# A change to a kernel

A Trainium2 kernel in raw Bass. Each change is traced through the code before it is run; then its result is given, and at the end why.

## The inputs

From the reference program:

~~~python
kernel_name = 'mk_adaln_attn_ffn_d1_seqx_r4_7770c5'
~~~

The reference program's inputs, by name, type and shape:

~~~text
x: float32 [2, 1024, 256]
fside_Bx2_0: float32 [2, 2]
condB_angle: float32 [2]
condB_zX: float32 [2]
condB_zY: float32 [2]
condB_zR: float32 [2]
L0_attn_WQ: float32 [256, 256]
L0_attn_bQ: float32 [256]
L0_attn_WK: float32 [256, 256]
L0_attn_bK: float32 [256]
L0_attn_WV: float32 [256, 256]
L0_attn_bV: float32 [256]
L0_attn_WO: float32 [16, 256]
L0_attn_bO: float32 [256]
L0_ffn_W_router: float32 [256, 8]
L0_ffn_b_router: float32 [8]
L0_ffn_W1: float32 [8, 256, 1024]
L0_ffn_b1: float32 [8, 1024]
L0_ffn_W2: float32 [8, 1024, 256]
L0_ffn_b2: float32 [8, 256]
~~~

## The kernel

This version passes the check below. Parts that the changes do not touch are left out, as marked.

~~~python
from contextlib import ExitStack
import concourse.bass as bass
import numpy as np
from concourse import mybir
ALU = mybir.AluOpType
ACT = mybir.ActivationFunctionType
AX_X = mybir.AxisListType.X
F32 = mybir.dt.float32
BF16 = mybir.dt.bfloat16
I32 = mybir.dt.int32
P = 128
NB, S, D = 2, 1024, 256
H, DH = 16, 16
E, FF = 8, 1024
SB = S // P
NBLK = NB * SB
DC = D // P
# ... lines 18 to 28 left out
PADW = 400
# ... lines 30 to 32 left out
KX = (D - 1) / S
KY = (S - 1) / D
SLOT_TILES = 2 * NB * S // P + E - 1
REGION = NB * S
HG = 4
NG = H // HG
# ... lines 39 to 47 stand in the diff
PART_SLOTS = 4
PROJ_BATCH = QK_CHUNKS + SB // 2
PROJECTION_WORDS = NB * S // P * H * (DH + 1) + 2 * 512 + PART_SLOTS * 3 * 256
ARENA = 37632
NEG = -1.0e30
CONST_PARTS = [("sheared", JB), ("row", SB), ("identity", P), ("mask_qk", P), ("mask_kq", P), ("before", P),
               ("lap_mid", P), ("lap_first", P), ("lap_last", P), ("lap_prev", P), ("lap_next", P),
               ("experts", E), ("tiles", SLOT_TILES), ("column", D), ("ones", P)]
CONST_AT, CONST_W = {}, 0
# ... lines 57 to 59 left out
def constants():
# ... lines 61 to 63 left out
    first, last = second.copy(), second.copy()
    first[1, 0] = 2
# ... lines 66 to 68 left out
    part = {
# ... lines 70 to 82 left out
class Steps:
    def __init__(self, eng, sem, base=0, hold=None):
        self.eng, self.sem, self.base, self.n = eng, sem, base, 0
        self.hold = hold or eng.wait_ge
    def mark(self, ins):
        ins.then_inc(self.sem, 1)
        self.n += 1
    def wait(self):
        self.hold(self.sem, self.base + self.n)
    def do(self, ins):
        self.mark(ins)
        self.wait()
def build(nc, x, shift, angle, zx, zy, zr, wq, bq, wk, bk, wv, bv, wo, bo, wr, br, w1, b1, w2, b2, consts, out):
    ctx = ExitStack()
    with ctx:
        def sb(name, shape, dt=F32):
            return ctx.enter_context(nc.sbuf_tensor(name, shape, dt))
        def sem(name):
            return ctx.enter_context(nc.semaphore(name))
        def dram(name, shape, dt=F32):
            return nc.dram_tensor(name, shape, dt, kind="Internal").ap()
# ... lines 104 to 113 left out
        def const(name):
            at, width = CONST_AT[name]
            return cst[:, at:at + width]
        ident = const("identity")
# ... lines 118 to 134 left out
        x1 = sb("x1", [P, NBLK, D])
# ... lines 136 to 139 left out
        ident_b = sb("ident_b", [P, P], BF16)
        mask_qk = sb("mask_qk", [P, P], BF16)
        mask_kq = sb("mask_kq", [P, P], BF16)
# ... lines 143 to 163 left out
        arena = sb("arena", [P, ARENA])
        def region(first=0):
            at = [first]
            def tile(shape, dt=F32):
                n = int(np.prod(shape))
                words = n if dt != BF16 else (n + 1) // 2
                flat = arena[:, at[0]:at[0] + words]
                at[0] += words
                assert at[0] <= ARENA, at[0]
                if dt != F32:
                    flat = flat.bitcast(dt)
                names = [f"a{i}" for i in range(len(shape))]
                if len(shape) == 1:
                    return flat
                return flat.rearrange(f"p ({' '.join(names)}) -> p {' '.join(names)}",
                                      **{n_: k for n_, k in zip(names, shape)})
            return tile
# ... lines 181 to 194 left out
        tile = region(ARENA - PROJECTION_WORDS)
        v_all = tile([NB, SB, H, DH + 1])
        resid = [tile([512]) for u in range(2)]
# ... lines 198 to 209 stand in the diff
        z = tile([NB, SB, DH + 1])
        z_t = tile([S])
        max_parts = region(ARENA - PROJECTION_WORDS - 2 * HG * SB)([2, HG * SB])
        du_t = [z_t[:, u * 512:(u + 1) * 512].rearrange("p (r c q) -> p r c q", r=2, c=DC) for u in range(2)]
        tile = region()
        w1_all = tile([E, DC, FF])
        x_tile = tile([D])
        x_t = tile([DC, P])
# ... lines 218 to 225 left out
        psum = ctx.enter_context(nc.psum_tensor("psum", [P, 8, 512], F32))
        banks = [psum[:, i] for i in range(8)]
# ... lines 228 to 258 left out
        stack_in = sem("stack_in")
        v_ready = sem("v_ready")
        v_group_ready = sem("v_group_ready")
        scored = sem("scored")
        exp_done = sem("exp_done")
        pv_done = sem("pv_done")
        max_scored = sem("max_scored")
        max_read = sem("max_read")
        max_steps = sem("max_steps")
        neg_ready = sem("neg_ready")
        neg_parted = sem("neg_parted")
        neg_in = sem("neg_in")
        o_read = sem("o_read")
        z_turned = sem("z_turned")
        o_normed = sem("o_normed")
        x1_ready = sem("x1_ready")
        norm_steps = sem("norm_steps")
        v_cleared = sem("v_cleared")
        pairs_cleared = sem("pairs_cleared")
        experts_in = sem("experts_in")
# ... lines 279 to 305 left out
        def warp_stages(eng):
# ... lines 307 to 315 left out
            with eng.Fori(0, SB // 4) as it:
                for i in range(2):
                    n = JB + 1 + i
                    yield "strip", 1, it * 2 + (i + 1), it * 2 + n, n % 2, it + n // 2
                    yield "taps", 0, it * 2 + i
            yield "project", 0
            with eng.Fori(SB // 2, SB) as it:
                yield "taps", 1, it
                yield "maxima", 0, it - SB // 2
# ... lines 325 to 382 stand in the diff
                for j in range(QK_CHUNKS):
                    kind, c, half = j // (2 * DC), j // 2 % DC, j % 2
                    sp.wait_ge(parts_ready, b * QK_CHUNKS + j + 1)
                    u = j % PART_SLOTS
                    sp.dma_start(qk_parts[kind, :, b * D + c * P:b * D + (c + 1) * P, half * 512:(half + 1) * 512]
# ... lines 388 to 390 left out
            def load_stack(n, g):
                if not isinstance(n, int) or n:
                    sp.wait_ge(stack_in, n * STACK_IN)
                for i, pair in enumerate(PRODUCTS):
                    for kind in range(2):
                        sp.dma_start(
                            stacks[i * DH:(i + 1) * DH, bass.ds(g, 1), kind].squeeze(1),
                            qk_parts[kind, pair[kind], bass.ds(n * (HG * DH), HG * DH)]
                            .rearrange("(h d) s -> d h s", h=HG)).then_inc(stack_in, 16)
# ... lines 400 to 403 left out
            for b in range(NB):
                sp.dma_start(padded_v[b, PAD_Y:PAD_Y + S, PAD_X:PAD_X + D], x[b]).then_inc(padded_done, 16)
# ... lines 406 to 417 left out
            for stage, b, *at in warp_stages(sp):
                if stage == "strip":
                    q, n, u, turn = at
# ... lines 421 to 439 left out
            def clear_pairs(part):
                rows = E * REGION // NG
# ... lines 442 to 444 left out
            def load_w1(e):
                sp.dma_start(w1_all[:, bass.ds(e, 1)].squeeze(1),
                             w1[bass.ds(e, 1)].squeeze(0).rearrange("(c p) f -> p c f", p=P)).then_inc(experts_in, 16)
            def load_w2(e):
                sp.dma_start(w2_all[:, e], w2[e].rearrange("(c p) d -> p c d", p=P)).then_inc(experts_in, 16)
# ... lines 450 to 474 stand in the diff
            for e in range(E - 4):
                load_w2(e)
            sp.wait_ge(slots_ready, NB)
# ... lines 478 to 480 left out
            def load_tile(t):
                sp.wait_ge(x_turned, t + 1)
                row = sp.value_load(tile_row[0:1, bass.ds(t, 1)], min_val=0, max_val=E * REGION - P)
                sp.dma_start(x_tile, pairs_x[bass.ds(row, P), :]).then_inc(x_in, 16)
            def load_home(t):
# ... lines 486 to 488 left out
                sp.dma_start(home_col[:], pair_home[bass.ds(row, P), :]).then_inc(home_in, 16)
# ... lines 490 to 512 left out
        def pool_hold(semaphore, value):
            nc.gpsimd.wait_ge(semaphore, value)
            nc.gpsimd.sem_inc(pool_held, 1)
# ... lines 516 to 567 left out
        def _(pool):
# ... lines 569 to 572 left out
            for stage, b, *at in warp_stages(pool):
                if stage == "strip":
                    q, n, u, turn = at
# ... lines 576 to 581 left out
                elif stage == "taps":
                    pair, = at
# ... lines 584 to 607 left out
                    with pool.If(beyond > 0):
                        for u in range(2):
                            steep_block(pool, b, pair * 2 + u, u, it)
            pool.wait_ge(xwT_done, NBLK + 2)
            g_ = nc.gpsimd
            g_.memset(v_group, 0.0).then_inc(v_cleared, 1)
            pool.wait_ge(v_cleared, 2)
            g_.memset(stacks[KROWS:KROWS + 3, :, 1], 1.0).then_inc(v_cleared, 1)
# ... lines 616 to 625 stand in the diff
                    for k in range(2):
                        g_.indirect_dma_start(pairs_x, bass.IndirectOffsetOnAxis(ap=x_index[:, k, i:i + 1], axis=0),
                                              du[:, i], None).then_inc(scattered, 16)
                for i in range(b * SB, (b + 1) * SB):
                    for k in range(2):
                        g_.indirect_dma_start(pair_home, bass.IndirectOffsetOnAxis(ap=x_index[:, k, i:i + 1], axis=0),
# ... lines 632 to 636 left out
            pool.wait_ge(pairs_cleared, 16 * (NG + 1))
# ... lines 638 to 645 left out
        def _(act):
# ... lines 647 to 661 left out
            for stage, b, *at in warp_stages(act):
                if stage == "strip":
                    q, n, u, turn = at
                    act.wait_ge(strip_stored[u], turn * 48 + 48)
                    for g in range(3):
                        k, half = g // 2, g % 2
# ... lines 668 to 672 left out
                elif stage == "taps":
                    pair, = at
                    steps = Steps(act, act_hats, pair * 4)
                    for u in range(2):
                        blk = pair * 2 + u
                        act.wait_ge(taps_landed[u], pair * 160 + 160)
# ... lines 679 to 688 left out
                        for ax in range(2):
                            h = hats[u][:, ax]
                            ins = nc.scalar.activation(h[:, 1], h[:, 3], ACT.Relu, bias=const("ones")[:, 0:1],
                                                       scale=-1.0)
                        ins.then_inc(hats_ready, 1)
                    for u in range(2):
                        blk = pair * 2 + u
                        act.wait_ge(warp_turned, blk + 1)
                        nc.scalar.activation(xwT[:, :, bass.ds(blk * P, P)],
                                             banks[6 + u][:, 0:D].rearrange("p (c q) -> p c q", c=DC),
                                             ACT.Copy).then_inc(xwT_done, 1)
                elif stage == "project":
                    act.wait_ge(weights_in, 16 * N_WEIGHTS)
                    for j in range(QK_CHUNKS):
                        kind, c, n = j // (2 * DC), j // 2 % DC, b * QK_CHUNKS + j
                        act.wait_ge(projected, b * PROJ_BATCH + j + 1)
                        if n >= PART_SLOTS:
# ... lines 706 to 741 stand in the diff
            def hidden(t):
                act.wait_ge(h_turned, t + 1)
                e = act.value_load(tile_expert[0:1, bass.ds(t, 1)], min_val=0, max_val=E - 1)
                for f in range(FC):
                    ins = nc.scalar.activation(hidden_t[:, f], banks[3 + f // 4][:, (f % 4) * P:(f % 4 + 1) * P],
# ... lines 747 to 752 left out
        def _(pe):
            pe.wait_ge(consts_in, 48)
            t_ = nc.tensor
            def chunk(bank, g, h, r):
                qb, kc, keys = chunk_of(r)
                head = bass.ds(h, 1)
                diagonal = qb // 4 == kc
                ins = t_.matmul(bank[:, 0:keys],
                                stacks[0:KROWS, bass.ds(g, 1), 0, head, qb * P:(qb + 1) * P].squeeze(1).squeeze(1),
                                stacks[0:KROWS, bass.ds(g, 1), 1, head, kc * 512:kc * 512 + keys].squeeze(1).squeeze(1),
                                start=True, stop=not diagonal)
                if diagonal:
                    at_ = qb * P - kc * 512
                    ins = t_.matmul(bank[:, at_:at_ + P], ident_b[:], mask_qk[:], start=False, stop=True)
                return ins
            def project_qk(bank, b, j):
                kind, c, half = j // (2 * DC), j // 2 % DC, j % 2
# ... lines 770 to 781 left out
            for stage, b, *at in warp_stages(pe):
                if stage == "strip":
                    q, n, u, turn = at
                    pe.wait_ge(band_landed[u], turn * 16 + 16)
                    for g in range(6):
                        k, half = g // 2, g % 2
# ... lines 788 to 792 left out
                        for r in range(4):
                            at_ = (4 * half + r) * PADW + x0
# ... lines 795 to 805 left out
                elif stage == "maxima":
                    h, = at
                    pe.wait_ge(stack_in, STACK_IN)
                    pe.wait_ge(masks_set, 3)
                    for r in range(CHUNKS // HG):
                        pe.wait_ge(max_read, h * (CHUNKS // HG) + (2 if r < 6 else r - 3))
                        chunk(banks[r % 6], 0, h, r).then_inc(max_scored, 1)
                elif stage == "project":
# ... lines 814 to 817 left out
                    if b:
                        pe.wait_ge(max_read, CHUNKS + 2)
                    for j in range(QK_CHUNKS):
                        project_qk(banks[j], b, j).then_inc(projected, 1)
                    for j in range(SB // 2):
                        pe.wait_ge(proj_read, b * QK_CHUNKS + j + 1)
                        project_v(banks[j], b, j).then_inc(projected, 1)
                    pe.wait_ge(proj_read, (b + 1) * QK_CHUNKS)
# ... lines 826 to 855 stand in the diff
                                        start=True, stop=True)
                elif what == "lap":
                    if last:
                        read("attend", min(i + 1, SB // 2 - 1))
# ... lines 860 to 869 left out
                elif what == "turn_du":
                    read("lap", i)
                    for m in range(2 * DC):
                        r, c = m // DC, m % DC
                        rows = du[:, b * SB + 2 * i + r]
# ... lines 875 to 881 left out
                elif what == "rank":
                    pe.wait_ge(chosen_ready, b + 1)
                    own = chosen[:, b * SB * E:(b + 1) * SB * E]
                    t_.matmul(bank[:, 0:SB * E], const("before"), own, start=True, stop=True)
                    ins = t_.matmul(bank[:, SB * E:2 * SB * E], const("ones"), own, start=True, stop=True)
# ... lines 887 to 943 stand in the diff
                    ins = t_.transpose(banks[2][:, c * P:(c + 1) * P], x_tile[:, c * P:(c + 1) * P], ident)
                ins.then_inc(x_turned, 1)
# ... lines 946 to 981 left out
            last = SLOT_TILES - 1
# ... lines 983 to 987 left out
        def _(dve):
# ... lines 989 to 1066 left out
            def rows_of(b):
# ... lines 1068 to 1101 left out
                dve.sem_inc(index_ready, 1)
# ... lines 1103 to 1117 left out
            dve.sem_inc(strips_turned, 12)
            dve.sem_inc(index_ready, 1)
            dve.sem_inc(strip_act, 3)
            dve.sem_inc(strip_dve, 3)
# ... lines 1122 to 1135 stand in the diff
            def what_it_leaves(b, j):
                kind, c, n = j // (2 * DC), j // 2 % DC, b * QK_CHUNKS + j
                dve.wait_ge(first_parts, n + 1)
# ... lines 1139 to 1150 left out
            def largest(bank, h, r):
                qb, kc, keys = chunk_of(r)
                return v.reduce_max(max_parts[:, kc, bass.ds(h * SB + qb, 1)], bank[:, 0:keys], AX_X)
            steps.do(v.memset(max_parts, -3.0e38))
            for stage, b, *at in warp_stages(dve):
                if stage == "strip":
                    q, n, u, turn = at
                    dve.wait_ge(strip_stored[u], turn * 48 + 48)
                    for g in range(3, 6):
                        k, half = g // 2, g % 2
                        w = XBLOCKS[k][1]
                        dve.wait_ge(strips_turned, n * 6 + g + 13)
                        v.tensor_copy(strip[u][0:w, k, 4 * half:4 * half + 4],
                                      banks[g][0:w, :].rearrange("p (r q) -> p r q", r=4)).then_inc(strip_dve, 1)
# ... lines 1165 to 1175 left out
                elif stage == "taps":
                    pair, = at
                    st = Steps(dve, warp_dve, pair * 10)
# ... lines 1179 to 1190 left out
                elif stage == "maxima":
                    h, = at
                    for r in range(CHUNKS // HG):
                        dve.wait_ge(max_scored, h * (CHUNKS // HG) + r + 1)
                        largest(banks[r % 6], h, r).then_inc(max_read, 1)
                elif stage == "project":
# ... lines 1197 to 1216 left out
                    dve.sem_inc(v_ready, 1)
            dve.wait_ge(xwT_done, NBLK + 2)
            steps.do(v.memset(z, 0.0))
            dve.wait_ge(max_read, CHUNKS + 2)
            lg, hot_1, hot_2, cand, both, pos = (rt[:, i] for i in range(6))
# ... lines 1222 to 1240 stand in the diff
                    v.tensor_copy(nr, bank[0:HG * SB, 0:P]).then_inc(max_read, 1)
                    dve.wait_ge(max_read, use + 3)
                    if not isinstance(n, int) or n:
                        dve.wait_ge(neg_in, n * 48)
                    st.do(v.tensor_copy(parts_[:, 0], nr))
                    st.do(v.tensor_tensor(nr, nr, parts_[:, 0], ALU.subtract))
# ... lines 1247 to 1272 stand in the diff
                        dve.sem_inc(x1_ready, SB)
                elif what == "lap":
                    rows = du[:, b * SB + 2 * i:b * SB + 2 * i + 2]
                    v.scalar_tensor_tensor(out=rows, in0=bank.rearrange("p (i d) -> p i d", i=2),
                                           scalar=z_cols[:, 1, b:b + 1], in1=rows, op0=ALU.mult,
                                           op1=ALU.add).then_inc(max_read, 1)
                elif what == "turn_du":
                    v.tensor_copy(du_t[i % 2].rearrange("p r c q -> p (r c q)"), bank).then_inc(max_read, 1)
                elif what == "logits":
                    v.tensor_tensor(lg[:, b * SB + 2 * i:b * SB + 2 * i + 2],
                                    bank[:, 0:2 * E].rearrange("p (i e) -> p i e", e=E),
                                    br_row[:].unsqueeze(1).broadcast_to([P, 2, E]), ALU.add).then_inc(max_read, 1)
                    if i == SB // 2 - 1:
                        dve.wait_ge(max_read, use + 3)
                        choose(b)
                elif what == "rank":
                    place(b, bank)
                    dve.sem_inc(max_read, 1)
                    dve.sem_inc(slots_ready, 1)
                elif what == "turn_b1":
                    v.tensor_copy(b1_cols.rearrange("p e f -> p (e f)"), bank[:, 0:E * FC]).then_inc(max_read, 1)
# ... lines 1294 to 1302 left out
            def choose(b):
# ... lines 1304 to 1319 left out
                dve.sem_inc(chosen_ready, 1)
            def place(b, bank):
# ... lines 1322 to 1324 left out
                before, cand_, idx_ = cand[:, own], cand[:, own], route[:, 6, own]
# ... lines 1326 to 1329 left out
                steps.do(v.tensor_tensor(pos[:, own], rank, before, ALU.add))
                stt(both[:, own], const("experts").unsqueeze(1).broadcast_to([P, SB, E]), float(REGION), pos[:, own],
                    ALU.mult, ALU.add)
                for k, hot in enumerate((hot_1, hot_2)):
                    tt(cand_, hot[:, own], both[:, own], ALU.mult)
# ... lines 1335 to 1349 stand in the diff
            ts(ex[:, 0], ex[:, 0], float(P - 1), ALU.add, 1.0 / P, ALU.mult)
            floor(ex[:, 1], ex[:, 0], ex_i[:], ex[:, 2])
            steps.do(v.tensor_copy(ex[:, 3], ex[:, 1]))
            for e in range(1, E):
                tt(ex[:, 3, e:e + 1], ex[:, 3, e - 1:e], ex[:, 3, e:e + 1], ALU.add)
            dve.wait_ge(pairs_cleared, 16 * (NG + 1))
# ... lines 1356 to 1367 left out
            dve.sem_inc(tiles_ready, 1)
# ... lines 1369 to 1373 left out
            def x_out(t):
                dve.wait_ge(x_turned, t + 2)
                v.tensor_copy(x_t, banks[2][:, 0:D].rearrange("p (c q) -> p c q", c=DC)).then_inc(x_t_ready, 1)
            def h_out(t):
                dve.wait_ge(h_made, t + 1)
                v.tensor_copy(h_tile.rearrange("p (a q) -> p a q", a=2), psum[:, 0:2]).then_inc(h_ready, 1)
# ... lines 1380 to 1408 left out
def kernel(**inputs):
# ... lines 1410 to 1413 left out
    for name in _INS:
        a = np.ascontiguousarray(inputs[name])
        arrays[name] = a
        args.append(nc.dram_tensor(name, a.shape, mybir.dt.from_np(a.dtype), kind="ExternalInput").ap())
    arrays["constants"] = constants()
    args.append(nc.dram_tensor("constants", arrays["constants"].shape, F32, kind="ExternalInput").ap())
    args.append(nc.dram_tensor("result", (NB, S, D), F32, kind="ExternalOutput").ap())
# ... lines 1421 to 1423 left out
~~~

## The check

Each version is built for the chip and then run in the instruction-level simulator with its race detector on. The run must end, and the outputs must be finite and agree with the reference within bounds. A version can fail by a data race, a semaphore race, a deadlock, NaN or inf, wrong values, a read of memory that it has not written, or a refusal by the build. The simulator fills memory that was never written with NaN and refuses most reads of bytes that still belong to an earlier tile.

## Change 1, to the kernel above

~~~diff
--- before.py
+++ after.py
@@ -39,9 +39,17 @@
 PRODUCTS = [(0, 0), (0, 1), (0, 2), (1, 0), (1, 1), (2, 0)]
 KROWS = DH * len(PRODUCTS)
 CHUNKS = HG * 12
-KEY_BLOCKS = [0, 4, 5, 6, 7, 1, 2, 3]
-CHUNKS_BEFORE = ([2] * 8 + [2, 2, 2, 1] * SB)[:26] + [0] * (SB * HG - 26)
-TURN_UNIT = 26
+STEPS = [(1, 0), (1, 7), (1, 1), (1, 6), (1, 2), (1, 5), (1, 3), (1, 4), (0, 0), (0, 3), (0, 1), (0, 2)]
+NS = len(STEPS)
+HALF_ENDS = {7: 1, 11: 0}
+SCORE_BANKS = 3
+OUT_BANK = 3
+SIDE_BANK = 4
+EARLY_PAIRS = {8: [(0, 7), (1, 7)], 9: [(0, 0), (1, 0)], 10: [(0, 1), (1, 1)], 11: [(0, 5), (1, 5)]}
+LATE_PAIRS = {0: [(0, 4), (1, 4)], 1: [(0, 2), (1, 2)], 2: [(0, 6), (1, 6)], 3: [(0, 9), (1, 9)],
+              4: [(0, 8), (1, 8)], 5: [(0, 3), (1, 3)], 6: [(0, 10), (1, 10)], 7: [(0, 11), (1, 11)]}
+LAST_PAIR = (1, 11)
+TURN_STEP = 8
 STACK_IN = 16 * 2 * len(PRODUCTS)
 N_WEIGHTS = 3 + 2 + 1 + 2 + 1 + 6
 QK_CHUNKS = 2 * DC * S // 512
@@ -198,12 +206,12 @@
         parts = [tile([3, 512], BF16) for u in range(PART_SLOTS)]
         tile = region()
         stacks = tile([NG, 2, HG, S], BF16)
-        probs = [[tile([S]) for h in range(HG)] for u in range(2)]
-        v_group = tile([SB, HG, 32])
+        probs = [[tile([512]) for h in range(HG)] for u in range(2)]
+        v_group = tile([2, SB, HG, 32])
         neg_max = tile([HG * SB])
         neg_rows = tile([P])
         neg_parts = tile([3, P], BF16)
-        o_group = tile([S])
+        o_group = tile([2, 512])
         normed = tile([4 * HG, DH + 1])
         inverse = tile([4 * HG])
         head_sum = tile([4, DH + 1])
@@ -325,58 +333,58 @@
             yield "project", 1
         ROUTE_PLAN = [("lap", 0), ("lap", 1), ("lap", 2), ("lap", 3), ("turn_du", 0), ("turn_du", 1), ("logits", 0),
                       ("turn_du", 2), ("logits", 1), ("turn_du", 3), ("logits", 2), ("logits", 3), ("rank", 0)]
-        def side_plan(last, chunks, project):
-            plan = [[] for _ in range(SB * HG)]
-            i = 0
-            for unit in range(SB * HG):
-                for _ in range(CHUNKS_BEFORE[unit] if chunks else 0):
-                    plan[unit].append(("chunk", i))
-                    i += 1
-            if last:
-                plan[2 * HG - 1] += [("sum", 0), ("sum", 1)]
-            if project:
-                plan[3 * HG - 1] += [("turn_z", 0), ("turn_z", 1)]
-                plan[4 * HG - 1] += [("attend", k) for k in range(4)]
-            if chunks:
-                plan[TURN_UNIT] += [("turn_max", 0)]
+        def attention_plan():
+            plan = [[[] for _ in STEPS] for _ in range(2 * NG)]
+            for n in range(2 * NG):
+                at = plan[n]
+                for s in range(NS):
+                    if n == 0 and s in LATE_PAIRS:
+                        early = [pair for t in sorted(EARLY_PAIRS) for pair in EARLY_PAIRS[t]]
+                        at[s] += [("pair", early[s], 1)] + [("pair", p, 1) for p in LATE_PAIRS[s]]
+                    elif n + 1 < 2 * NG and s in LATE_PAIRS:
+                        at[s] += [("pair", p, n + 1) for p in LATE_PAIRS[s]]
+                    elif n + 2 < 2 * NG and s in EARLY_PAIRS:
+                        at[s] += [("pair", p, n + 2) for p in EARLY_PAIRS[s]]
+                if n + 1 < 2 * NG:
+                    at[TURN_STEP].append(("turn_max", 0, n + 1))
+                at[10].insert(0, ("sum", 1, n))
+                if n:
+                    at[2].insert(0, ("sum", 0, n - 1))
+                if n == NG:
+                    for i, s in ((0, 3), (1, 4)):
+                        at[s].append(("turn_z", i, 0))
+                    for i, s in ((0, 5), (1, 6), (2, 7), (3, 8)):
+                        at[s].append(("attend", i, 0))
+                if n == 2 * NG - 1:
+                    for (what, i), s in zip(ROUTE_PLAN, (1, 2, 3, 4, 5, 6, 6, 7, 7, 8, 8, 9, 11)):
+                        at[s].append((what, i, 0))
             return plan
-        def uses_of(plan):
-            return sum(map(len, plan))
+        ATTENTION = attention_plan()
+        FIRST_USE = CHUNKS + 1
+        LAST_USES = FIRST_USE + sum(len(uses) for at in ATTENTION for uses in at)
+        LAST_PLAN = ([("sum", 0, 2 * NG - 1), ("turn_z", 0, 1), ("turn_z", 1, 1)] + [("attend", k, 1) for k in range(4)]
+                     + [("turn_b1", 0, 1)] + [(what, i, 1) for what, i in ROUTE_PLAN])
+        LAST_RING = [4, 6, 5, 7, 0, 1, 2, 3]
+        USE_OF = {}
+        for n_, at_ in enumerate(ATTENTION):
+            for uses_ in at_:
+                for what_ in uses_:
+                    USE_OF[what_] = FIRST_USE + len(USE_OF)
+        for what_ in LAST_PLAN:
+            USE_OF[what_] = FIRST_USE + len(USE_OF)
+        assert USE_OF["sum", 0, 2 * NG - 1] == LAST_USES
+        USE_OF["turn_max", 0, 0] = CHUNKS
+        def side_banks(use):
+            if use >= LAST_USES:
+                return LAST_RING[(use - LAST_USES) % len(LAST_RING)]
+            return SIDE_BANK + 2 * (use % 2)
+        def uses_read_before(use):
+            if use >= LAST_USES:
+                return LAST_USES + max(use - LAST_USES - len(LAST_RING) + 1, 0)
+            return use - 1
         def chunk_of(r):
             qb, kc = (r, 0) if r < 4 else (4 + (r - 4) // 2, (r - 4) % 2)
             return qb, kc, min((qb + 1) * P - kc * 512, 512)
-        PLAN = side_plan(True, True, False)
-        FIRST_PLAN = side_plan(False, True, False)
-        NEXT_PLAN = side_plan(True, True, True)
-        END_PLAN = side_plan(True, False, False)
-        for step, use in enumerate(ROUTE_PLAN):
-            END_PLAN[min(9 + step, SB * HG - 1) if step < len(ROUTE_PLAN) - 1 else SB * HG - 1].append(use)
-        def attention_groups(eng):
-            m = CHUNKS + 1
-            yield 0, 0, 1, m, FIRST_PLAN, True
-            m += uses_of(FIRST_PLAN)
-            with eng.Fori(1, NG - 1) as g:
-                yield g, g, g + 1, (g - 1) * uses_of(PLAN) + m, PLAN, False
-            m += uses_of(PLAN) * (NG - 2)
-            yield NG - 1, NG - 1, 0, m, PLAN, False
-            m += uses_of(PLAN)
-            yield NG, 0, 1, m, NEXT_PLAN, False
-            m += uses_of(NEXT_PLAN)
-            with eng.Fori(1, NG - 1) as g:
-                yield g + NG, g, g + 1, (g - 1) * uses_of(PLAN) + m, PLAN, False
-            m += uses_of(PLAN) * (NG - 2)
-            yield 2 * NG - 1, NG - 1, None, m, END_PLAN, False
-        LAST_PLAN = ([("sum", 0), ("sum", 1), ("turn_z", 0), ("turn_z", 1)] + [("attend", k) for k in range(4)]
-                     + [("turn_b1", 0)] + ROUTE_PLAN)
-        LAST_BANKS = 8
-        def side_bank(last, use):
-            return (banks[(6 + use) % LAST_BANKS], LAST_BANKS) if last else (banks[6 + use % 2], 2)
-        def uses_until(plan, what):
-            return [use for unit in plan for use in unit].index(what) + 1
-        def z_batch(n):
-            return 0 if isinstance(n, int) and n <= NG or not isinstance(n, int) and n.max_val <= NG else 1
-        LAST_USES = (CHUNKS + 1 + uses_of(FIRST_PLAN) + uses_of(PLAN) * 2 * (NG - 2) + uses_of(PLAN)
-                     + uses_of(NEXT_PLAN) + uses_of(END_PLAN))
         @block.sync
         def _(sp):
             def store_parts(b):
@@ -450,25 +458,25 @@
             sp.wait_ge(homes_set, 1)
             sp.dma_start(pair_home.rearrange("(q p) one -> q (p one)", p=P), no_home).then_inc(pairs_cleared, 16)
             store_neg(0, 0)
-            with sp.Fori(0, NG - 1) as g:
+            for g in range(NG - 1):
                 store_neg(g + 1, g + 1)
-                sp.wait_ge(pv_done, (g + 1) * SB + 2)
+                sp.wait_ge(pv_done, (g + 1) * NS)
                 load_stack(g + NG, g)
                 clear_pairs(g)
             store_neg(NG, 0)
-            sp.wait_ge(pv_done, NG * SB + 2)
+            sp.wait_ge(pv_done, NG * NS)
             load_stack(2 * NG - 1, NG - 1)
             clear_pairs(NG - 1)
             load_w2(E - 1)
-            with sp.Fori(1, NG) as g:
+            for g in range(1, NG):
                 store_neg(g + NG, g)
-                sp.wait_ge(pv_done, (g + NG) * SB + 2)
+                sp.wait_ge(pv_done, (g + NG) * NS)
                 for i in range(2):
                     load_w1(g * 2 - 2 + i)
             sp.wait_ge(v_group_ready, 2 * NG)
             for e in (E - 3, E - 2):
                 load_w2(e)
-            sp.wait_ge(pv_done, 2 * NG * SB + 2)
+            sp.wait_ge(pv_done, 2 * NG * NS)
             for e in (E - 2, E - 1):
                 load_w1(e)
             sp.wait_ge(x1_ready, NBLK)
@@ -616,10 +624,12 @@
             pool.wait_ge(v_cleared, 3)
             def groups_of_v(b):
                 pool.wait_ge(v_ready, b + 1)
-                with pool.Fori(0, NG) as g:
-                    pool_hold(pv_done, (g + b * NG) * SB + 2)
-                    g_.tensor_copy(v_group[:, :, :, 0:DH + 1],
-                                   v_all[:, b, :, bass.ds(g * HG, HG)]).then_inc(v_group_ready, 1)
+                for g in range(NG):
+                    n = b * NG + g
+                    if n >= 2:
+                        pool.wait_ge(pv_done, (n - 1) * NS)
+                    g_.tensor_copy(v_group[:, n % 2, :, :, 0:DH + 1],
+                                   v_all[:, b, :, g * HG:(g + 1) * HG]).then_inc(v_group_ready, 1)
             def scatter(b):
                 pool.wait_ge(slots_ready, b + 1)
                 for i in range(b * SB, (b + 1) * SB):
@@ -706,36 +716,39 @@
                             act.wait_ge(parts_stored[j % PART_SLOTS], 16 * (n // PART_SLOTS))
                         nc.scalar.activation(parts[j % PART_SLOTS][:, 0], banks[j], ACT.Identity,
                                              bias=bqk[:, kind, c:c + 1]).then_inc(first_parts, 1)
-            def exponentials(n, j):
-                kt = KEY_BLOCKS[j]
-                act.wait_ge(pv_done, n * SB + (j + 1))
-                for h in range(HG):
-                    act.wait_ge(scored, n * (SB * HG) + (j * HG + h + 1))
-                    slot = (j * HG + h) % 2
-                    nc.scalar.activation(
-                        probs[j % 2][h][:, kt * P:S],
-                        psum[:, 2 * slot:2 * slot + 2].rearrange("p a q -> p (a q)")[:, kt * P:S],
-                        ACT.Exp, scale=DH ** -0.5).then_inc(exp_done, 1)
-            def copy_output(n):
-                act.wait_ge(pv_done, n * SB + (SB + 2))
-                act.wait_ge(o_normed, n + 1)
-                nc.scalar.activation(o_group.rearrange("p (a q) -> p a q", a=2), psum[:, 4:6],
-                                     ACT.Copy).then_inc(o_read, 1)
+            def exponential(n, s, h):
+                half, kt = STEPS[s]
+                at = n * NS + s
+                turn = at * HG + h
+                q0 = max(kt * P - half * 512, 0)
+                if at >= 2:
+                    act.wait_ge(pv_done, at - 1)
+                act.wait_ge(scored, turn + 1)
+                nc.scalar.activation(probs[at % 2][h][:, q0:512], banks[turn % SCORE_BANKS][:, q0:512],
+                                     ACT.Exp, scale=DH ** -0.5).then_inc(exp_done, 1)
+            def copy_output(n, half):
+                drain = 2 * n + 1 - half
+                act.wait_ge(pv_done, n * NS + (NS if half == 0 else 8))
+                if drain >= 2:
+                    act.wait_ge(o_normed, drain - 1)
+                nc.scalar.activation(o_group[:, half], banks[OUT_BANK], ACT.Copy).then_inc(o_read, 1)
             def scale(b):
                 act.wait_ge(x1_ready, SB * (b + 1))
                 nc.scalar.activation(du[:, b * SB:(b + 1) * SB].rearrange("p i d -> p (i d)"),
                                      x1[:, b * SB:(b + 1) * SB].rearrange("p i d -> p (i d)"), ACT.Identity,
                                      bias=z_cols[:, 4, b:b + 1], scale=z_cols[:, 3, b:b + 1]).then_inc(scaled, 1)
             act.wait_ge(z_ready, 2)
-            for n, _, _, _, plan, first in attention_groups(act):
-                if plan is END_PLAN:
+            for n in range(2 * NG):
+                if n == 2 * NG - 1:
                     scale(0)
-                exponentials(n, 0)
-                if not first:
-                    copy_output(n - 1)
-                for j in range(1, SB):
-                    exponentials(n, j)
-            copy_output(2 * NG - 1)
+                for s in range(NS):
+                    for h in range(HG):
+                        exponential(n, s, h)
+                        if h == 2 and s == 8:
+                            copy_output(n, 1)
+                        if h == 2 and s == 0 and n:
+                            copy_output(n - 1, 0)
+            copy_output(2 * NG - 1, 0)
             scale(1)
             act.wait_ge(gap_ready, 1)
             nc.scalar.activation(route[:, 1], route[:, 0], ACT.Exp).then_inc(gap_exp, 1)
@@ -826,30 +839,31 @@
                     pe.wait_ge(v_ready, b + 1)
             pe.wait_ge(masks_set, 3)
             pe.wait_ge(xwT_done, NBLK + 2)
-            def side(n, g, first_use, use, what, i):
-                last = isinstance(n, int) and n == 2 * NG
-                b = 1 if last else 0
-                plan = [LAST_PLAN] if last else END_PLAN
-                bank, again = side_bank(last, use)
-                pe.wait_ge(max_read, first_use + max(use - again + 1, 0) + 2)
+            def side(what, i, m):
+                use = USE_OF[what, i, m]
+                last = use >= LAST_USES
+                b = m
+                bank = banks[side_banks(use)]
+                pe.wait_ge(max_read, uses_read_before(use) + 2)
                 def read(what_, i_):
-                    pe.wait_ge(max_read, first_use + uses_until(plan, (what_, i_)) + 2)
-                if what == "chunk":
-                    ins = chunk(bank, g, i // (CHUNKS // HG), i % (CHUNKS // HG))
+                    pe.wait_ge(max_read, USE_OF[what_, i_, b] + 1 + 2)
+                if what == "pair":
+                    pair, r = i
+                    for k in range(2):
+                        ins = chunk(banks[side_banks(use) + k], m % NG, 2 * pair + k, r)
                 elif what == "turn_max":
-                    pe.wait_ge(neg_ready, n + 1)
+                    pe.wait_ge(neg_ready, m + 1)
                     ins = t_.transpose(bank[0:HG * SB, 0:P], neg_max, ident)
                 elif what == "sum":
-                    pe.wait_ge(o_read, n + 1)
+                    pe.wait_ge(o_read, 2 * m + 1 - i + 1)
                     for k in range(4):
-                        at_ = (4 * i + k) * P
-                        ins = t_.transpose(bank[:, k * P:(k + 1) * P], o_group[:, at_:at_ + P], ident)
+                        ins = t_.transpose(bank[:, k * P:(k + 1) * P], o_group[:, i, k * P:(k + 1) * P], ident)
                 elif what == "turn_z":
-                    pe.wait_ge(o_normed, n + 1)
+                    pe.wait_ge(o_normed, 2 * NG * (b + 1))
                     for k in range(4):
-                        ins = t_.transpose(bank[0:DH + 1, k * P:(k + 1) * P], z[:, z_batch(n), 4 * i + k], ident)
+                        ins = t_.transpose(bank[0:DH + 1, k * P:(k + 1) * P], z[:, b, 4 * i + k], ident)
                 elif what == "attend":
-                    pe.wait_ge(z_turned, z_batch(n) + 1)
+                    pe.wait_ge(z_turned, b + 1)
                     for k in range(2):
                         at_ = (2 * i + k) * P
                         ins = t_.matmul(bank[:, k * D:(k + 1) * D], z_t[0:DH + 1, at_:at_ + P], wo_rows[:],
@@ -887,57 +901,61 @@
                 elif what == "turn_b1":
                     ins = t_.transpose(bank[:, 0:E * FC], b1_rows[:], const("identity")[0:E * FC, 0:E * FC])
                 ins.then_inc(max_scored, 1)
-            def weighted(n, j, half):
-                kt = KEY_BLOCKS[j]
-                if half:
-                    pe.wait_ge(exp_done, n * (SB * HG) + (HG * (j + 1) + 2))
-                    if j == 0:
-                        pe.wait_ge(o_read, n + 1)
-                        pe.wait_ge(v_group_ready, n + 1)
+            def weighted(n, s):
+                half, kt = STEPS[s]
+                at = n * NS + s
+                q0 = max(kt * P - half * 512, 0)
+                first, last = kt == 0, s in HALF_ENDS
+                pe.wait_ge(exp_done, (at + 1) * HG)
+                if first:
+                    pe.wait_ge(v_group_ready, n + 1)
+                    if 2 * n + 1 - half:
+                        pe.wait_ge(o_read, 2 * n + 1 - half)
+                for h in range(HG):
+                    ins = t_.matmul(banks[OUT_BANK][32 * h:32 * h + 32, q0:512], v_group[:, n % 2, kt, h],
+                                    probs[at % 2][h][:, q0:512], start=first, stop=last)
+                ins.then_inc(pv_done, 1)
+            def score(n, s, h):
+                half, kt = STEPS[s]
+                g = n % NG
+                turn = (n * NS + s) * HG + h
+                if turn >= SCORE_BANKS:
+                    pe.wait_ge(exp_done, turn - SCORE_BANKS + 1)
                 q0 = max(kt * P, half * 512)
-                for h in range(HG):
-                    ins = t_.matmul(banks[4 + half][32 * h:32 * h + 32, q0 - half * 512:512],
-                                    v_group[:, kt, h], probs[j % 2][h][:, q0:(half + 1) * 512],
-                                    start=j == 0, stop=j == SB - 1)
-                if half == 0 or kt >= SB // 2:
-                    ins.then_inc(pv_done, 1)
-            def score(n, g, j, h):
-                kt = KEY_BLOCKS[j]
-                unit = j * HG + h
-                pe.wait_ge(exp_done, n * (SB * HG) + (unit + 1))
-                for half in range(kt // 4, 2):
-                    q0 = max(kt * P, half * 512)
-                    bank = banks[2 * (unit % 2) + half]
-                    diagonal = q0 == kt * P
-                    ins = t_.matmul(bank[:, q0 - half * 512:512],
-                                    stacks[0:KROWS + 3, bass.ds(g, 1), 1, h, kt * P:(kt + 1) * P].squeeze(1),
-                                    stacks[0:KROWS + 3, bass.ds(g, 1), 0, h, q0:(half + 1) * 512].squeeze(1),
-                                    start=True, stop=not diagonal)
-                    if diagonal:
-                        at_ = kt * P - half * 512
-                        ins = t_.matmul(bank[:, at_:at_ + P], ident_b[:], mask_kq[:], start=False, stop=True)
+                bank = banks[turn % SCORE_BANKS]
+                diagonal = q0 == kt * P
+                ins = t_.matmul(bank[:, q0 - half * 512:512],
+                                stacks[0:KROWS + 3, g, 1, h, kt * P:(kt + 1) * P],
+                                stacks[0:KROWS + 3, g, 0, h, q0:(half + 1) * 512], start=True, stop=not diagonal)
+                if diagonal:
+                    at_ = kt * P - half * 512
+                    ins = t_.matmul(bank[:, at_:at_ + P], ident_b[:], mask_kq[:], start=False, stop=True)
                 ins.then_inc(scored, 1)
-            side(0, 0, CHUNKS, 0, "turn_max", 0)
+            side("turn_max", 0, 0)
             pe.wait_ge(v_cleared, 3)
-            for n, g, following, uses, plan, first in attention_groups(pe):
+            before = None
+            for n in range(2 * NG):
                 pe.wait_ge(neg_in, n * 48 + 48)
-                if following is not None:
-                    pe.wait_ge(stack_in, n * STACK_IN + 2 * STACK_IN)
-                use = 0
-                for j in range(SB):
-                    for h in range(HG):
-                        for what, i in plan[j * HG + h]:
-                            side(n + 1 if what == "turn_max" else n, following, uses, use, what, i)
-                            use += 1
-                        score(n, g, j, h)
-                        if h % 2 and (j or not first):
-                            half = 1 - h // 2
-                            if half or KEY_BLOCKS[j - 1] < SB // 2:
-                                weighted(n if j else n - 1, (j - 1) % SB, half)
-            for half in (1, 0):
-                weighted(2 * NG - 1, SB - 1, half)
-            for use, (what, i) in enumerate(LAST_PLAN):
-                side(2 * NG, None, LAST_USES, use, what, i)
+                for s in range(NS):
+                    uses = ATTENTION[n][s]
+                    if s == 0 and n + 1 < 2 * NG:
+                        pe.wait_ge(stack_in, (min(n + 2, 2 * NG - 1) + 1) * STACK_IN)
+                    score(n, s, 0)
+                    for use in uses[:1]:
+                        side(*use)
+                    score(n, s, 1)
+                    score(n, s, 2)
+                    if before is not None:
+                        weighted(*before)
+                    before = n, s
+                    for use in uses[1:2]:
+                        side(*use)
+                    score(n, s, 3)
+                    for use in uses[2:]:
+                        side(*use)
+            weighted(*before)
+            for use in LAST_PLAN:
+                side(*use)
             def turn_x(t):
                 pe.wait_ge(x_in, t * 16 + 16)
                 for c in range(DC):
@@ -1122,14 +1140,10 @@
             dve.sem_inc(strip_stored[0], 48)
             dve.sem_inc(strip_stored[1], 48)
             dve.sem_inc(warp_mixed, 2)
-            dve.sem_inc(exp_done, 2)
-            dve.sem_inc(pv_done, 2)
             dve.sem_inc(max_read, 2)
-            dve.sem_inc(o_read, 1)
             dve.sem_inc(x_turned, 1)
             dve.sem_inc(h_ready, 1)
             dve.sem_inc(y_ready, 1)
-            dve.sem_inc(o_normed, 1)
             for o, name in ((ident_b, "identity"), (mask_qk, "mask_qk"), (mask_kq, "mask_kq")):
                 v.tensor_copy(o[:], const(name)).then_inc(masks_set, 1)
             dve.sem_inc(xwT_done, 2)
@@ -1222,19 +1236,23 @@
             def negate(n):
                 Steps(dve, max_steps, n * 4).do(v.tensor_tensor(neg_max, max_parts[:, 0], max_parts[:, 1], ALU.max))
                 v.tensor_scalar(neg_max, neg_max, -1.0, None, ALU.mult).then_inc(neg_ready, 1)
-            def side(n, first_use, k, what, i):
-                use = first_use + k
-                last = isinstance(n, int) and n == 2 * NG
-                b = 1 if last else 0
-                bank, _ = side_bank(last, k)
+            def side(what, i, m):
+                use = USE_OF[what, i, m]
+                n = b = m
+                at = side_banks(use)
+                bank = banks[at]
                 if what == "lap" and i == 0:
                     react(b)
                 dve.wait_ge(max_scored, use + 1)
-                if what == "chunk":
-                    largest(bank, i // (CHUNKS // HG), i % (CHUNKS // HG)).then_inc(max_read, 1)
-                    if i == CHUNKS - 1:
+                if what == "pair":
+                    pair, r = i
+                    qb, kc, keys = chunk_of(r)
+                    part = max_parts[:, kc].rearrange("p (h q) -> p h q", h=HG)
+                    v.reduce_max(part[:, 2 * pair:2 * pair + 2, qb], psum[:, at:at + 2, 0:keys],
+                                 AX_X).then_inc(max_read, 1)
+                    if i == LAST_PAIR:
                         dve.wait_ge(max_read, use + 3)
-                        negate(n + 1)
+                        negate(m)
                 elif what == "turn_max":
                     st = Steps(dve, max_steps, n * 4 + 1)
                     nr, parts_ = neg_rows[0:HG * SB], neg_parts[0:HG * SB]
@@ -1247,26 +1265,25 @@
                     st.do(v.tensor_copy(parts_[:, 1], nr))
                     v.tensor_tensor(parts_[:, 2], nr, parts_[:, 1], ALU.subtract).then_inc(neg_parted, 1)
                 elif what == "sum":
-                    st = Steps(dve, norm_steps, (n - 1) * 5 + 3 * i)
+                    turn = 2 * n + 1 - i
+                    st = Steps(dve, norm_steps, turn * 2)
+                    if turn:
+                        dve.wait_ge(o_normed, turn)
                     o = bank.rearrange("p (k c) -> p k c", c=32)
                     st.do(v.reciprocal(inverse, o[:, :, DH]))
                     v.tensor_tensor(normed, o[:, :, 0:DH + 1], inverse.unsqueeze(2).broadcast_to([P, 4 * HG, DH + 1]),
                                     ALU.mult).then_inc(max_read, 1)
                     dve.wait_ge(max_read, use + 3)
                     st.do(v.tensor_reduce(head_sum, normed.rearrange("p (k h) d -> p k d h", h=HG), AX_X, ALU.add))
-                    zb = z[:, z_batch(n), 4 * i:4 * i + 4]
-                    ins = v.tensor_tensor(zb, zb, head_sum, ALU.add)
-                    if i:
-                        ins.then_inc(o_normed, 1)
-                    else:
-                        st.do(ins)
+                    zb = z[:, n // NG, 4 * i:4 * i + 4]
+                    v.tensor_tensor(zb, zb, head_sum, ALU.add).then_inc(o_normed, 1)
                 elif what == "turn_z":
                     v.tensor_copy(z_t[0:DH + 1, i * 512:(i + 1) * 512], bank[0:DH + 1, :]).then_inc(max_read, 1)
                     if i:
                         dve.wait_ge(max_read, use + 3)
                         dve.sem_inc(z_turned, 1)
                 elif what == "attend":
-                    rows = x1[:, z_batch(n) * SB + 2 * i:z_batch(n) * SB + 2 * i + 2]
+                    rows = x1[:, b * SB + 2 * i:b * SB + 2 * i + 2]
                     v.tensor_tensor(rows, rows, bank.rearrange("p (i d) -> p i d", i=2), ALU.add).then_inc(max_read, 1)
                     if i == 3:
                         dve.wait_ge(max_read, use + 3)
@@ -1335,15 +1352,13 @@
                     steps.do(v.tensor_reduce(idx_, cand_, AX_X, ALU.add))
                     steps.do(v.tensor_copy(x_index[:, k, own], idx_))
             negate(0)
-            side(0, CHUNKS, 0, "turn_max", 0)
-            for n, g, following, uses, plan, first in attention_groups(dve):
-                use = 0
-                for unit in plan:
-                    for what, i in unit:
-                        side(n + 1 if what == "turn_max" else n, uses, use, what, i)
-                        use += 1
-            for use, (what, i) in enumerate(LAST_PLAN):
-                side(2 * NG, LAST_USES, use, what, i)
+            side("turn_max", 0, 0)
+            for at_ in ATTENTION:
+                for uses in at_:
+                    for use in uses:
+                        side(*use)
+            for use in LAST_PLAN:
+                side(*use)
             gap, e_gap, m1, m2, w_1, w_2, _, den = (route[:, i] for i in range(8))
             tt(gap, m2, m1, ALU.subtract)
             dve.sem_inc(gap_ready, 1)
~~~

### Trace

1. Hunks in order.
- Constants: `STEPS` (12 half-width steps), three score banks 0 to 2, `OUT_BANK` 3, side banks from 4, and pair tables.
- Arena: `probs` tiles go from [S] to [512], `v_group` gains a factor of 2, and `o_group` becomes [2, 512]. Everything behind them in that region moves.
- Plans: `ATTENTION`, `USE_OF`, `LAST_PLAN`, `side_banks`, `uses_read_before`.
- SP: waits on `pv_done` now count `NS` per group.
- Pool: `groups_of_v` is unrolled over two slots and loses `pool_hold`.
- ACT: `exponential` and `copy_output(n, half)`.
- PE: `side`, `weighted`, `score` and the main loop.
- DVE: four seeding `sem_inc`s go (`exp_done`, `pv_done`, `o_read`, `o_normed`); `side` uses pair reductions and `norm_steps` becomes 2 per turn.

2. Do the pairs cover all the chunks? The early r are 7, 0, 1, 5 and the late r are 4, 2, 6, 9, 8, 3, 10, 11, which makes 12 values times 2 pairs times 2 heads = 48. For n=0, step s holds `early[s]` and two late pairs, so (1,11) comes last at step 7. `negate(m)` then runs on DVE before step 8's pairs for n+2 overwrite `max_parts`, and its first op waits through `Steps`. Covered.

3. Score banks. `score` at turn t waits for `exp_done` >= t-2, which is the exponential of turn t-3, the last user of bank t%3. Turn 3 waits for 1. The last turn, 383, waits for 381. A side use goes to 4/5 or 6/7, and a pair fills both. PE waits for `max_read` >= use-1+2. With the seed of 2, that means uses 0 to use-2 are read, so the alternate bank is free.

4. Probs slots. `exponential` at step `at` waits for `pv_done` >= at-1, so `weighted` of at-2 has finished. That `weighted` is issued in step at-1 after `score(…, 2)`. PE's scores 0 to 2 of a step need at most the exponential of head 3 two steps back or head 0 of the current one. For turn 4at+2 the need is exp 4at, which only needs `weighted(at-2)`, issued earlier. No cycle.

5. Output bank. `weighted(n,8)` (half 0, start) waits for `o_read` >= 2n+1, which `copy_output(n,1)` supplies at s=8, h=2 after `pv_done` >= 12n+8. `weighted(n,7)` is issued inside step 8 before it. `weighted(n+1,0)` needs 2n+2, from the copy at s=0 of n+1. Each half starts with kt=0, covering all 512 columns, and the heads lie in four different quadrants. The zero region in the Trainium skill's PSUM page is bank times quadrant, so the four groups do not clear each other.

6. `o_group` reuse. Drain d writes half slot 1 or 0 after `o_normed` >= d-1, and the same slot's last sum was drain d-2, counted as d-1. Sum (1,n) sits at step 10 and sum (0,n-1) at step 2, matching turns 2n and 2n-1. With the seed on `o_normed` removed, `turn_z` waits for 8 and 16. These agree.

7. Stacks. PE at n=0 waits for 3 stacks; at n=4 it waits for 7, and load 6 needs `pv_done` >= 36; at n=5 it waits for 8, and load 7 needs 48, while 59 are already issued. The early pairs for n+2 are covered by the same wait. `w1_all` expert e overlays stack slot e//2: experts 0, 1 load after `pv_done` >= 60 (group 4 done), 4, 5 after 84, and 6, 7 after 96. Correct order.

8. `v_group`: slot n%2 is rewritten after `pv_done` >= (n-1)*12, that is after group n-2. The pad columns come from the whole-tile memset. `pool_held` loses increments; a reader of that count is not printed, so nothing rests on it.

9. The arena move needs addresses in words. The old region ran: stacks 16384, probs 8192 (24576), v_group 1024 (25600), neg tiles 352 (25952), o_group 1024 (26976), normed 272, inverse 16, head_sum 68 (27332), z 272 (27604), z_t 1024 (28628). The new region is: stacks 16384, probs 4096 (20480), v_group 2048 (22528), neg tiles 352 (22880), o_group 1024 (23904), the three small ones 356 (24260), z 272 (24532), z_t 1024 (25556). So `z_t` moved from [27604, 28628) to [24532, 25556). What overlays it?

10. The expert weights overlay it. The second region begins with `w1_all` 16384, `x_tile` 256 and `x_t` 256, so later tiles start at 16896 or above. `w2_all`'s own line is left out, but its size follows from the loads: 8 experts of FF/128 * 256 = 2048 words, fp32, since an SP DMA cannot cast. That is 16384 words. Outside the arena (150528 of about 212992 bytes per partition) only about 15616 words remain, with `x1` among their users, so it must lie in the arena. Its start W is then between 16896 and 37632-16384 = 21248. Experts 0 to 3 cover [W, W+8192), which starts at 21248 or lower and ends at 25088 or higher. The new `z_t` start, 24532, is inside for every possible W. W=19200 would end experts 0 to 3 at 27392, below the old `z_t`, which fits the old load order.

11. When are experts 0 to 3 loaded? The SP code is `sp.wait_ge(x1_ready, NBLK)` followed directly by `for e in range(E - 4): load_w2(e)`. Only afterwards comes `sp.wait_ge(slots_ready, NB)`. `x1_ready` reaches 16 at batch 1's `attend` 3 (`dve.sem_inc(x1_ready, SB)`).

12. Is `z_t` dead by then? The attend matmuls are finished. But `du_t` is `z_t[:, u * 512:(u + 1) * 512]`, and in `LAST_PLAN` the uses after `attend` 3 are `turn_b1`, four laps, then `turn_du` 0 to 3 and `logits` 0 to 3, interleaved, and `rank`. `v.tensor_copy(du_t[i % 2]…, bank)` writes those words, and the logits matmuls consume the turned `du`. No SP wait between `x1_ready` and these loads covers them. The four 1 MiB DMAs write [24532, ...) in the same window as DVE's writes. Engines run independently, and the only order a DMA has here is the semaphore SP waited on, which is raised before `turn_du`. This suspicion stays open to the end.

13. Remaining places: in `LAST_RING`, use 0 takes bank 4 and banks 0 to 3 come from the fifth use on, after the last exponentials and the last `o_read`. The old `z` is dead after `turn_z`, so only `z_t` is exposed. DVE's pair reduction reads two PSUM banks with a [P, 2, keys] pattern into [P, 2], which is legal.

14. Weighing: the attention schedule itself closes on every wait traced. The shrunken `probs` slid `z_t`/`du_t` under w2 experts loaded after `x1_ready`, unordered with batch 1's `turn_du` and `logits`. Wrong routing values might follow, but the detector should meet the unordered writes first. The forecast is a data race in the arena near the end of attention.

Verdict before the run: it fails with a data race (chance of passing: 6 in 100).

### Result

The version failed with a data race.

~~~text
RaceCondition: Single-core race (core 0)
WRITE(arena) without proper synchronization with prior op WRITE(arena) that updates experts_in to 224, but this WRITE only waited on experts_in >= 80. The prior op is SDMA packets on HWDGE queue of SP (qSPDynamicHW) engines 0,1,2,3,4,5,6,7,8,9,10,11,12,13,14,15 (#199 on engine 0).
Prior Instruction I-405 :  SP DMACopy out=[dt.float32@arena_set+23296:[[37632, 128], [256, 8], [1, 256]]] in=[dt.float32@L0_ffn_W2_set+524288:[[256, 128], [32768, 8], [1, 256]]] queue=qSPDynamicHW mode=Copy oob_is_err=True cce_op=AluOpType.bypass single_packet=False ant_dge_precooked=True  update:S[experts_in]+=16
Current Instruction I-9755 : DVE TensorCopy wait:S[max_scored]>=271 out=[dt.float32@arena_set+24532:[[37632, 128], [1, 512]]] in=[dt.float32@psum_set:[[4096, 128], [1, 512]]]  update:S[max_read]++1
~~~

## Trying a fix

Steps 9 to 12 found it. The SP copy at 23296, source offset 524288, is expert 2 of `w2_all`, covering 23296 to 25343. The DVE copy at 24532 is `turn_du` 0, use 270. Restoring `z_t` to 27604 clears experts 0 to 3, which end at 27392, without delaying loads.

~~~diff
--- before.py
+++ after.py
@@ -216,4 +216,5 @@
         inverse = tile([4 * HG])
         head_sum = tile([4, DH + 1])
+        tile([3 * S])
         z = tile([NB, SB, DH + 1])
         z_t = tile([S])
~~~

The 3072 spacer words put `z` at 27332 and `z_t` at [27604, 28628), their addresses before the change. `z_t` then lies above experts 0 to 3 and below `max_parts` at 29120. `z` still overlaps expert 3's tail, but `turn_z` has read it before `x1_ready` reaches 16. The run had already reached `turn_du`, so the attention schedule is largely proven. The remaining risk is a later fault in the tail, such as an unprinted reader of `pool_held`. Chance of passing: 84 in 100.

The patched version passed the check.

The run confirms that moving `z` and `z_t` back clears the race and that no second fault was hidden behind it; the patched version was not run on a chip. The patch cures the fault and adds no wait. It gives up the 3072 words that the smaller tiles freed below `z`, and keeps the whole schedule. Issuing the loads of experts 0 to 3 after `sp.wait_ge(slots_ready, NB)` was another place; that was not run.

## Why change 1 failed

An engine's writes and a DMA's are ordered only by waits or explicit drains and what follows from them, and SP's last wait before these loads, `x1_ready`, is met before batch 1's `turn_du` uses. Before the change the address alone protected these lines.

A chip could be harmed too: the Trainium skill's page "DMA: Bandwidth & Descriptors" says that only the full completion semaphore shows that a DMA's data has landed. DVE does not wait for it here, so weights or `du_t` can be overwritten. This was not run on a chip.

The trace in hindsight. The forecast was right, by the right cause. Steps 9 to 12 decided it; the message settles W as 19200, which step 10 only bounded from the unprinted `w2_all` line, and names the expert and the write.
Step 4 is false in its path: "head 3 two steps back or head 0 of the current one" should be head 3 of the previous step, since turn 4at+2 needs `exp_done` 4at, turn 4at-1. That exponential itself waits for `pv_done` >= at-2, so "only needs `weighted(at-2)`" should be `weighted(at-3)`, except where `copy_output` stands before it on ACT: there it is `weighted(at-2)`. The no-cycle result holds, and the patched version passes with that schedule unchanged.
Step 8's "so nothing rests on it" does not follow from a reader that is not printed; the run of the patched version shows only that the check met no fault from it. No second fault was named, and the run of the patched version showed none.

To carry over. When a tile in a hand-packed overlay changes size, recompute the word range of every later tile. Where a range now overlaps a tile of another overlay, check that semaphore waits order the accesses to the shared words, DMAs included.
